# A change to a kernel

A Trainium2 kernel in Tile for eight cores. Each change is traced through the code before it is run; then its result is given, and at the end why.

## The inputs

From the reference program:

~~~python
kernel_name = 'mk_vit_tower_postln_d1_tok_img1024_r4_8a078d'
~~~

The reference program's inputs, by name, type and shape, before any split over the cores:

~~~text
x: bfloat16 [16, 3, 96, 96]
L0_tok_W: bfloat16 [768, 256]
L0_attn_ln1_g: bfloat16 [256]
L0_attn_ln1_b: bfloat16 [256]
L0_attn_Wqkv: bfloat16 [256, 768]
L0_attn_bqkv: bfloat16 [768]
L0_attn_Wo: bfloat16 [256, 256]
L0_attn_bo: bfloat16 [256]
L0_attn_ln2_g: bfloat16 [256]
L0_attn_ln2_b: bfloat16 [256]
L0_attn_W1: bfloat16 [256, 1024]
L0_attn_b1: bfloat16 [1024]
L0_attn_W2: bfloat16 [1024, 256]
L0_attn_b2: bfloat16 [256]
L0_ffn_W1: bfloat16 [8, 256, 1024]
L0_ffn_b1: bfloat16 [8, 1024]
L0_ffn_W2: bfloat16 [8, 1024, 256]
L0_ffn_b2: bfloat16 [8, 256]
L0_ffn_Wr: bfloat16 [256, 8]
L0_ffn_br: bfloat16 [8]
~~~

## The kernel

This version passes the check below.

~~~python
import numpy as np
import ml_dtypes
from concourse import bass, mybir
from concourse.libnrt import PhysicalAddress, get_dma_mask_from_physical, logical_to_physical_core_id
from concourse.masks import make_identity
BF = mybir.dt.bfloat16
F32 = mybir.dt.float32
U32 = mybir.dt.uint32
ACT = mybir.ActivationFunctionType
ALU = mybir.AluOpType
AX = mybir.AxisListType
EPS = 1e-5
GRP = [list(range(8))]
_PHYS = [logical_to_physical_core_id(lg, 0, trn_type="TRN2") for lg in range(128)]
PARTNER = {_PHYS[lg]: _PHYS[lg ^ 1] for lg in range(128)}
NEG = -1e30
def input_shard_spec():
    return {"x": (("core_a", "core_b", "hbm"), None, None, None)}
CL = {}
def _consts():
    parts = []
    off = 0
    def add(name, a):
        nonlocal off
        full = np.zeros((128, a.shape[1]), np.float32)
        full[: a.shape[0]] = a
        CL[name] = (off, a.shape[1])
        off += a.shape[1]
        parts.append(full)
    t = np.arange(72)
    n = t % 36
    b = t // 36
    p = np.arange(128)
    d = p % 16
    inv = 1.0 / 10000.0 ** (np.arange(0, 16, 2, dtype=np.float64) / 16)
    ang = n[None, :] * inv[d % 8][:, None]
    add("cos", np.cos(ang))
    add("sin", np.sin(ang) * np.where(d < 8, -1.0, 1.0)[:, None])
    k36 = np.arange(36)
    add("mS", np.where(k36[None, :] <= n[:, None], 0.0, NEG))
    add("mT", np.where((b[:, None] == b[None, :]) & (n[:, None] <= n[None, :]), 0.0, NEG))
    ip = np.zeros((72, 128))
    ip[t, b * 64 + n] = 1
    add("ip", ip)
    add("bs", p[:, None] // 64 == np.arange(2)[None, :])
    CL["wide"] = off
    add("hm", np.repeat(p[:, None] // 16 % 4 == np.arange(4)[None, :], 144, axis=1))
    d36 = np.zeros((128, 36))
    for bb in range(2):
        d36[bb * 64 + k36, k36] = -1
    add("d36", np.repeat(d36, 8, axis=1))
    CL["split"] = off
    add("io8", np.tile(np.arange(8), (128, 1)))
    add("one", np.ones((128, 1)))
    sl = np.arange(256)
    add("ers", np.tile((sl % 32) * 8 + sl // 32, (128, 1)))
    add("e40", np.tile((32 + np.arange(40)) * 8, (128, 1)))
    add("u8", (t[:, None] < t[None, :]) * 8.0)
    CL["blk"] = off
    add("blk0", (np.arange(4)[:, None] == np.arange(128)[None, :] // 32) * 1.0)
    CL["perm"] = off
    for hb in range(2):
        add(f"perm{hb}", np.tile(np.arange(8) ^ (4 * hb), (128, 1)))
    return np.concatenate(parts, axis=1).astype(ml_dtypes.bfloat16)
def kernel(tc, ins, outs):
    nc = tc.nc
    V, G, A, T, SY = nc.vector, nc.gpsimd, nc.scalar, nc.tensor, nc.sync
    out = outs[0]
    cdat = _consts()
    cdram = nc.inline_tensor(cdat, name="cst")
    from contextlib import ExitStack
    ET = mybir.EngineType
    with ExitStack() as es:
        es.enter_context(tc.manual_schedule(engines={ET.PE, ET.Activation, ET.DVE}))
        wp = es.enter_context(tc.tile_pool(name="wp", bufs=1))
        xr = wp.tile([96, 6, 96], BF, name="xr")
        for q_ in range(6):
            (SY, A, G)[q_ % 3].dma_start(out=xr[q_ * 16 : q_ * 16 + 16], in_=ins["x"][q_ // 3, q_ % 3].rearrange("(g p) w -> p g w", p=16))
        oall = [wp.tile([72, 4, 256], BF, name=f"oall{i}") for i in range(2)]
        zt = wp.tile([128, 512], BF, name="zt")
        V.memset(zt[:], 0.0)
        for i in range(2):
            V.memset(oall[i][:], 0.0)
        yd = wp.tile([128, 2, 2, 128], BF, name="yd")
        zrecv = wp.tile([128, 256], BF, name="zrecv")
        cc = es.enter_context(
            tc.collective(replica_groups=GRP, shared_outs=[oall[0][:], oall[1][:], yd[:], zrecv[:]], sems=4)
        )
        s1, s2, s3, s4 = cc.sems
        def to_partner(dst, src, sem):
            n_eng = 0
            for arm in tc.SwitchCoreId([ET.Pool], n=128):
                phys = PARTNER[arm.pa.phys]
                pa = PhysicalAddress.from_phys(phys)
                mask = get_dma_mask_from_physical(arm.pa.phys, phys)
                n_eng = bin(mask).count("1")
                cc.remote_dma(dst, src, remote_sem=sem, pid=pa.pnc, routing_id=pa.rid, dma_engine_mask=mask)
            cc.wait_inc(sem, n_eng, acquire=[dst])
        wt = wp.tile([96, 8, 256], BF, name="wt")
        idt = wp.tile([128, 128], BF, name="idt")
        make_identity(nc, idt[:])
        cst = wp.tile([128, CL["blk"]], BF, name="cst_sb")
        blk = wp.tile([128, 128], BF, name="blk")
        perm = wp.tile([72, 8], BF, name="perm")
        G.memset(blk[:], 0.0)
        wq = wp.tile([128, 2, 768], BF, name="wq")
        wo = wp.tile([128, 2, 256], BF, name="wo")
        w1 = wp.tile([128, 2, 1024], BF, name="w1")
        w2 = wp.tile([128, 8, 256], BF, name="w2")
        e1 = wp.tile([128, 8, 1024], BF, name="e1")
        e2 = wp.tile([128, 4, 8, 256], BF, name="e2")
        f1 = wp.tile([128, 2, 1024], BF, name="f1")
        f2 = wp.tile([128, 8, 256], BF, name="f2")
        b1t = wp.tile([128, 4, 128], BF, name="b1t")
        b2t = wp.tile([128, 256], BF, name="b2t")
        fb1 = wp.tile([8, 128], BF, name="fb1")
        fb2 = wp.tile([1, 256], BF, name="fb2")
        G.memset(b1t[:], 0.0)
        G.memset(b2t[:], 0.0)
        wr = wp.tile([128, 2, 8], BF, name="wr")
        rwa_ = wp.tile([128, 640], F32, name="rwa")
        rwb_ = wp.tile([128, 128], F32, name="rwb")
        rwc_ = wp.tile([128, 512], F32, name="rwc")
        V.memset(rwa_[:], 0.0)
        G.memset(rwb_[:], 0.0)
        G.memset(rwc_[:], 0.0)
        rwa, rwb, rwc = rwa_[:].bitcast(BF), rwb_[:].bitcast(BF), rwc_[:].bitcast(BF)
        RA = {"L0_attn_bqkv": 0, "L0_attn_ln1_g": 1, "L0_attn_ln1_b": 2, "L0_attn_ln2_g": 3, "L0_attn_ln2_b": 4}
        RB = {"L0_attn_bo": 0, "L0_attn_b2": 4}
        RC = {"L0_attn_b1": 3, "L0_ffn_br": 7}
        def C(nm, p=128):
            if nm == "I":
                return idt[0:p, :]
            o, w = CL[nm]
            return cst[0:p, o : o + w]
        def sel(i, n):
            return C("I")[:, i : i + 1].to_broadcast([128, n])
        def ld(eng, dst, src):
            eng.dma_start(out=dst, in_=src)
        def lr(eng, rw, i, key):
            src = ins[key]
            n = src.shape[-1]
            ld(eng, rw[i : i + 1, 0:n], src[0:1, :] if len(src.shape) == 2 else src[:].unsqueeze(0))
        sp = es.enter_context(tc.tile_pool(name="sp", bufs=1))
        ebase = sp.tile([72, 8], F32, name="ebase")
        epst = sp.tile([72, 1], F32, name="epst")
        G.memset(epst[:], EPS)
        G.memset(ebase[:], float(np.e))
        v17 = sp.tile([72, 16, 17], BF, name="v17")
        G.memset(v17[:], 1.0)
        qbf = sp.tile([128, 640], BF, name="qbf")
        G.memset(qbf[:, 576:640], 0.0)
        split = CL["split"]
        A.preload_act_table_set("natural_log_exp_and_others")
        ld(SY, wt[:], ins["L0_tok_W"].rearrange("(i q) h -> q i h", q=96))
        ld(SY, wq[:], ins["L0_attn_Wqkv"].rearrange("(k p) n -> p k n", p=128))
        def rows(*ks):
            for k_ in ks:
                lr(SY, *((rwb, RB[k_]) if k_ in RB else (rwc, RC[k_])), k_)
        pid = SY.partition_id()
        half = pid % 2
        for k_ in ("L0_attn_ln1_g", "L0_attn_ln1_b", "L0_attn_ln2_g", "L0_attn_ln2_b"):
            lr(SY, rwa, RA[k_], k_)
        ld(SY, cst[:, 0 : CL["wide"]], cdram[:, 0 : CL["wide"]])
        lr(SY, rwa, 0, "L0_attn_bqkv")
        ld(SY, cst[:, CL["wide"] : split], cdram[:, CL["wide"] : split])
        ld(SY, w1[:], ins["L0_attn_W1"].rearrange("(k p) n -> p k n", p=128))
        ld(SY, wo[:], ins["L0_attn_Wo"].rearrange("(k p) n -> p k n", p=128))
        def ew1(j):
            ld(SY, e1[:, 2 * j : 2 * j + 2, :], ins["L0_ffn_W1"][bass.ds(half * 4 + j, 1)].rearrange("e (k p) n -> p (e k) n", p=128))
        ld(SY, w2[:], ins["L0_attn_W2"].rearrange("(k p) n -> p k n", p=128))
        rows("L0_attn_bo", "L0_attn_b2")
        ew1(0)
        rows("L0_attn_b1", "L0_ffn_br")
        ew1(1)
        ld(SY, wr[:], ins["L0_ffn_Wr"].rearrange("(k p) n -> p k n", p=128))
        ld(SY, cst[0:72, split:], cdram[0:72, split : CL["blk"]])
        ew1(2)
        ld(SY, perm[:], cdram[0:72, bass.ds(half * 8 + CL["perm"], 8)])
        ld(SY, blk[0:4], cdram[0:4, CL["blk"] : CL["perm"]])
        ew1(3)
        ld(SY, b1t[0:8], ins["L0_ffn_b1"][bass.ds(half * 4, 4)].rearrange("e (f p) -> f e p", p=128))
        ld(SY, b2t[0:4], ins["L0_ffn_b2"][bass.ds(half * 4, 4), :])
        for j in range(4):
            ld(SY, e2[:, j], ins["L0_ffn_W2"][bass.ds(half * 4 + j, 1)].rearrange("e (f p) n -> p (e f) n", p=128))
        wsw = wp.tile([128, 2, 512], BF, name="wsw")
        sv = wq[:, :, 0:512].rearrange("p k (h x e) -> p k h x e", x=2, e=8)
        dv = wsw[:].rearrange("p k (h x e) -> p k h x e", x=2, e=8)
        for k in range(2):
            for x in range(2):
                G.tensor_copy(out=dv[:, k, :, x, :], in_=sv[:, k, :, 1 - x, :])
        bsv = rwa[0:1, 0:512].rearrange("p (h x e) -> p h x e", x=2, e=8)
        bdv = rwa[0:1, 768:1280].rearrange("p (h x e) -> p h x e", x=2, e=8)
        for x in range(2):
            G.tensor_copy(out=bdv[:, :, x, :], in_=bsv[:, :, 1 - x, :])
        hm_ = cst[:, CL["hm"][0] : CL["hm"][0] + 576].rearrange("p (j t) -> p j t", j=4)
        hf32 = sp.tile([128, 1], F32, name="hf32")
        G.tensor_copy(out=hf32[:], in_=hm_[:, 3, 0:1])
        d36x = cst[:, CL["d36"][0] : CL["d36"][0] + 288].rearrange("p (k h) -> p k h", h=8)
        ph1 = es.enter_context(ExitStack())
        px = ph1.enter_context(tc.psum_pool(name="px", bufs=1))
        ph2 = ExitStack()
        XX = px.tile([128, 1536], F32, name="XX")
        X1, X3 = XX[0:72, 320:576], XX[0:72, 832:1088]
        BA, BB, BC = (XX[:, i * 512 : i * 512 + 512] for i in range(3))
        CUT = 192
        jt = [BC[:, 64:512], True]
        def warm(*ns):
            ns = [min(n, jt[0].shape[-1]) for n in ns]
            return [T.matmul(jt[0][:, 0:n], zt[:, 0:128], zt[:, 0:n], start=jt[1], stop=True, skip_group_check=True) for n in ns]
        pools = [ph2.enter_context(tc.psum_pool(name="pp", bufs=5))]
        def ps(nm, shape, dt=F32):
            return pools[0].tile(shape, dt, name=nm, tag="ps")
        def loose(ws, rs):
            for w in ws:
                for r_ in rs:
                    tc.declare_no_dep(w.ins, r_.ins, reason="other PSUM banks")
        def lstats(i, xin, cut):
            st = sp.tile([72, 2, 6], F32, name=f"st{i}")
            return st, V.bn_stats(out=st[:, 0], in_=xin[:, 0:cut])
        def lnorm(i, xin, o, st, cut, table=None):
            mv = sp.tile([72, 2], F32, name=f"mv{i}")
            ve = sp.tile([72, 1], F32, name=f"ve{i}")
            rs = sp.tile([72, 1], F32, name=f"rs{i}")
            xc = sp.tile([72, 256], BF, name=f"xc{i}")
            if st is None:
                st = sp.tile([72, 1, 6], F32, name=f"st{i}")
            i1 = V.bn_stats(out=st[:, st.shape[1] - 1], in_=xin[:, cut:256])
            V.bn_aggr(out=mv[:], in_=st[:].rearrange("p a b -> p (a b)"))
            A.activation(out=ve[:], in_=mv[:, 1:2], func=ACT.Ln, bias=epst[:])
            A.activation(out=rs[:], in_=ve[:], func=ACT.Exp, scale=-0.5)
            if table:
                A.preload_act_table_set(table)
            i2 = V.tensor_scalar(out=xc[:], in0=xin, scalar1=mv[:, 0:1], scalar2=None, op0=ALU.subtract)
            V.tensor_scalar(out=o, in0=xc[:], scalar1=rs[:], scalar2=None, op0=ALU.mult)
            return [i1, i2]
        def transpose2(pt, src):
            for k in range(2):
                T.transpose(pt[k], src[:, k * 128 : k * 128 + 128], C("I", 72)[:, 0:72])
            return pt
        warm(*[512] * 8)
        xp = sp.tile([96, 16, 36], BF, name="xp")
        xsrc = xr[:].rearrange("p g (x w) -> p w g x", w=16)
        xdst = xp[:].rearrange("p w (g x) -> p w g x", g=6)
        V.tensor_copy(out=xdst[:, 0:9], in_=xsrc[:, 0:9])
        A.activation(out=xdst[:, 9:16], in_=xsrc[:, 9:16], func=ACT.Copy)
        xpf = xp[:].rearrange("p w s -> p (w s)")
        S = [sp.tile([96, 4, 72], BF, name=f"S{hf}") for hf in range(2)]
        for hf in range(2):
            pt = ps(f"ptx{hf}", [96, 288])
            for j in range(3):
                c0 = j * 192 + hf * 96
                T.matmul(pt[:].rearrange("p (r j) -> p j r", j=3)[:, j], xpf[:, c0 : c0 + 96], C("I", 96)[:, 0:96], start=(j == 0), stop=(j == 2), skip_group_check=True)
            src = pt[:].rearrange("p (n i) -> p i n", i=4)
            if hf == 0:
                V.tensor_copy(out=S[hf][:], in_=src)
            else:
                A.activation(out=S[hf][:], in_=src, func=ACT.Copy)
        warm(512)
        jt[1] = False
        head, tail = (0, CUT), (CUT, 256)
        def acc(dst, lhs, rhs, parts=(head, tail), start=False, stop=False):
            return [T.matmul(dst[:, a:b], lhs, rhs[:, a:b], start=start, stop=stop, skip_group_check=True) for a, b in parts]
        def embed(dst, part, start=False, ks=(0, 2, 4, 6, 1, 3, 5, 7)):
            res = []
            for i in ks:
                res += acc(dst, S[i % 2][:, i // 2, :], wt[:, i, :], (part,), start=(start and i == 0))
            return res
        embed(X1, head, True)
        st1, rd = lstats(1, X1, CUT)
        loose(embed(X1, tail, True), [rd])
        cp1 = ps("cp1", [128, 8])
        cols1 = sp.tile([128, 8], F32, name="cols1")
        bcol = sp.tile([128, 2], BF, name="bcol")
        w1s = wp.tile([128, 2, 1024], BF, name="w1s")
        n1 = sp.tile([72, 256], BF, name="n1")
        rds = [rd] + lnorm(1, X1, n1[:], st1, CUT)
        loose(embed(X3, tail, True) + embed(X3, tail) + warm(448), rds)
        for i in range(2):
            for k in range(2):
                T.matmul(cp1[:, 2 * i + k : 2 * i + k + 1], rwa[:, k * 128 : k * 128 + 128], sel(i + 1, 1), start=True, stop=True)
                T.matmul(cp1[:, 4 + 2 * i + k : 5 + 2 * i + k], rwa[:, k * 128 : k * 128 + 128], sel(i + 3, 1), start=True, stop=True)
        embed(X3, head, ks=(0, 2, 4, 6, 1))
        qk = ps("qk", [128, 4, 72])
        sw = ps("sw", [128, 4, 72])
        pt1 = transpose2([ps(f"pt1{k}", [128, 72], BF)[:] for k in range(2)], n1)
        for dst, o in ((qk, 0), (sw, 768)):
            for c in range(4):
                T.matmul(dst[:, c], rwa[:, o + c * 128 : o + c * 128 + 128], sel(0, 72), start=(c == 0), stop=False, skip_group_check=True)
        V.tensor_copy(out=cols1[:], in_=cp1[:])
        G.tensor_copy(out=bcol[:], in_=cols1[:, 6:8])
        for k in range(2):
            G.tensor_scalar(out=w1s[:, k], in0=w1[:, k], scalar1=cols1[:, 4 + k : 5 + k], scalar2=None, op0=ALU.mult)
        nT = sp.tile([128, 2, 72], BF, name="nT")
        V.tensor_scalar(out=nT[:, 0], in0=pt1[0], scalar1=cols1[:, 0:1], scalar2=cols1[:, 2:3], op0=ALU.mult, op1=ALU.add)
        A.activation(out=nT[:, 1], in_=pt1[1], func=ACT.Identity, scale=cols1[:, 1:2], bias=cols1[:, 3:4])
        for dst, w in ((qk, wq), (sw, wsw)):
            for k in range(2):
                for c in range(4):
                    T.matmul(dst[:, c], w[:, k, c * 128 : c * 128 + 128], nT[:, k], start=False, stop=(k == 1), skip_group_check=True)
        vps = ps("vps", [72, 256])
        T.matmul(vps[:], sel(0, 72), rwa[:, 512:768], start=True, stop=False)
        for k in range(2):
            T.matmul(vps[:], nT[:, k], wq[:, k, 512:768], start=False, stop=(k == 1))
        t1 = sp.tile([128, 4, 72], BF, name="t1")
        t2 = sp.tile([128, 4, 72], BF, name="t2")
        r = sp.tile([128, 4, 72], BF, name="r")
        cosb = C("cos").unsqueeze(1).to_broadcast([128, 4, 72])
        sinb = C("sin").unsqueeze(1).to_broadcast([128, 4, 72])
        V.tensor_tensor(out=t1[:], in0=qk[:], in1=cosb, op=ALU.mult)
        V.tensor_tensor(out=t2[:], in0=sw[:], in1=sinb, op=ALU.mult)
        V.tensor_tensor(out=r[:], in0=t1[:], in1=t2[:], op=ALU.add)
        A.activation(out=v17[:, :, 0:16], in_=vps[:].rearrange("p (h d) -> p h d", d=16), func=ACT.Copy)
        V.tensor_tensor(out=qbf[:, 0:432].rearrange("p (j t) -> p j t", j=3),
                        in0=r[:, 0:2].rearrange("p c t -> p (c t)").unsqueeze(1).to_broadcast([128, 3, 144]), in1=hm_[:, 0:3], op=ALU.mult)
        A.activation(out=qbf[:, 432:576], in_=r[:, 0:2].rearrange("p c t -> p (c t)"), func=ACT.Copy, scale=hf32[:])
        qb = qbf[:, 0:576].rearrange("p (j c b q) -> p c b j q", j=4, c=2, b=2)
        m = sp.tile([128, 16], BF, name="m")
        md = sp.tile([128, 2, 36, 8], BF, name="md")
        scs = []
        for c in range(2):
            sc = ps(f"sc{c}", [128, 8, 36])
            scs.append(sc)
            T.matmul(sc[:], C("ip", 72), C("mS", 72).unsqueeze(1).to_broadcast([72, 8, 36]), start=True, stop=False,
                     skip_group_check=True)
        sTs = [ps(f"sT{g}", [72, 2, 4, 36]) for g in range(4)]
        def sT_mask(g):
            T.matmul(sTs[g][:], C("I", 72)[:, 0:72], C("mT", 72).rearrange("p (b q) -> p b q", b=2).unsqueeze(2).to_broadcast([72, 2, 4, 36]),
                     start=True, stop=False, skip_group_check=True)
        def sT_main(g):
            p0 = g % 2 * 64
            T.matmul(sTs[g][:], r[p0 : p0 + 64, 2 + g // 2, :], qb[p0 : p0 + 64, g // 2], start=False, stop=False, skip_group_check=True)
        for g in range(3):
            sT_mask(g)
        embed(X3, head, ks=(0, 2, 4, 6))
        for u in range(2):
            sc = scs[u]
            for j in range(4):
                for c in range(2):
                    for b in range(2):
                        q0 = j * 144 + c * 72 + b * 36
                        T.matmul(sc[b * 64 : b * 64 + 64, c * 4 + j, :], qbf[u * 64 : u * 64 + 64, q0 : q0 + 64],
                                 r[u * 64 : u * 64 + 64, 2 + c, b * 36 : b * 36 + 36], start=False, stop=True, skip_group_check=True)
        for u in range(2):
            V.tensor_reduce(out=m[:, u * 8 : u * 8 + 8], in_=scs[u][:], axis=AX.X, op=ALU.max)
            V.tensor_tensor(out=md[:, u], in0=d36x, in1=m[:, u * 8 : u * 8 + 8].unsqueeze(1).to_broadcast([128, 36, 8]), op=ALU.mult)
        for g in range(3):
            sT_main(g)
        embed(X3, head, ks=(1, 3))
        sT_mask(3)
        sT_main(3)
        pT = sp.tile([72, 16, 72], BF, name="pT")
        for g in (0, 2, 1, 3):
            for b in range(2):
                T.matmul(sTs[g][:, b], C("bs")[:, b : b + 1].to_broadcast([128, 72]),
                         md[:, g % 2, :, (g // 2) * 4 : (g // 2) * 4 + 4].rearrange("p j h -> p h j"), start=False, stop=True, skip_group_check=True)
            A.activation(out=pT[:, g * 4 : g * 4 + 4].rearrange("p h (b q) -> p b h q", b=2), in_=sTs[g][:], func=ACT.Exp, scale=0.25)
        acc(X1, sel(0, 72), rwb[:, 0:256])
        on = sp.tile([72, 256], BF, name="on")
        onv = on[:].rearrange("p (c u h d) -> p u c h d", c=2, u=2, d=16)
        for u in range(2):
            ops_ = ps(f"ops{u}", [72, 8, 17])
            for i in range(8):
                hh = i // 4 * 8 + u * 4 + i % 4
                T.matmul(ops_[:, i, :], pT[:, hh, :], v17[:, hh, :], start=True, stop=True)
            acc(X3, sel(4 * u, 72), rwb[:, 0:256])
            if u == 0:
                embed(X3, head, ks=(5, 7))
            rz = sp.tile([72, 8], F32, name=f"rz{u}")
            V.reciprocal(out=rz[:], in_=ops_[:, :, 16])
            V.tensor_tensor(out=onv[:, u], in0=ops_[:, :, 0:16].rearrange("p (c h) d -> p c h d", c=2),
                            in1=rz[:].rearrange("p (c h) -> p c h", c=2).unsqueeze(3).to_broadcast([72, 2, 4, 16]), op=ALU.mult)
        embed(X3, head, ks=(3, 5, 7))
        warm(448)
        ph2.close()
        pb = ph1.enter_context(tc.psum_pool(name="pb", bufs=1, reuse_waits="tile"))
        hps = [pb.tile([128, 8, 64], F32, name=f"hps{g}") for g in range(4)]
        pools[0] = ph1.enter_context(tc.psum_pool(name="pc", bufs=1, reuse_waits="tile"))
        jt[:] = hps[3][:].rearrange("p f s -> p (f s)"), True
        pto = transpose2([ps("pto", [128, 72], BF)[:], hps[0][:].rearrange("p f s -> p (f s)").bitcast(BF)[:, 0:72]], on)
        warm(256)
        oT = sp.tile([128, 2, 72], BF, name="oT")
        V.tensor_copy(out=oT[:, 0], in_=pto[0])
        A.activation(out=oT[:, 1], in_=pto[1], func=ACT.Copy)
        for k in range(2):
            acc(X1, oT[:, k], wo[:, k, :], stop=(k == 1))
        def bias_h(g):
            T.matmul(hps[g][:], b1t[:, g, :], C("I")[:, 0:8].unsqueeze(2).to_broadcast([128, 8, 64]),
                     start=True, stop=False, skip_group_check=True)
        warm(512)
        gps = [hps[g][:].rearrange("p f s -> p (f s)")[:, 0:144].rearrange("p (f t) -> p f t", f=2) for g in range(4)]
        for f in range(8):
            T.matmul(gps[f // 2][:, f % 2], rwc[:, f * 128 : f * 128 + 128], sel(3, 72), start=(f % 2 == 0), stop=False, skip_group_check=True)
            for k in range(2):
                T.matmul(gps[f // 2][:, f % 2], w1[:, k, f * 128 : f * 128 + 128], bcol[:, k : k + 1].to_broadcast([128, 72]),
                         start=False, stop=False, skip_group_check=True)
        n2 = sp.tile([72, 256], BF, name="n2")
        lnorm(2, X1, n2[:], None, 0, "gelu_and_others")
        for k in range(2):
            acc(X3, oT[:, k], wo[:, k, :])
        pt2 = ps("pt2", [128, 2, 72], BF)
        transpose2([pt2[:, 0], pt2[:, 1]], n2)
        mT = sp.tile([128, 2, 72], BF, name="mT")
        V.tensor_copy(out=mT[:], in_=pt2[:])
        gT = sp.tile([128, 8, 72], BF, name="gT")
        for g in range(4):
            for k in range(2):
                for f in (2 * g, 2 * g + 1):
                    T.matmul(gps[g][:, f % 2], w1s[:, k, f * 128 : f * 128 + 128], mT[:, k], start=False, stop=(k == 1), skip_group_check=True)
            A.activation(out=gT[:, g * 2 : g * 2 + 2], in_=gps[g], func=ACT.Gelu)
        for part in (head, tail):
            for f in range(8):
                ws = acc(X3, gT[:, f], w2[:, f, :], (part,), stop=(f == 7))
                if part == tail:
                    loose(ws, [rd])
            if part == head:
                st3, rd = lstats(3, X3, CUT)
        A.preload_act_table_set("natural_log_exp_and_others")
        yb = sp.tile([72, 256], BF, name="yb")
        rds = [rd] + lnorm(3, X3, yb[:], st3, CUT, "gelu_and_others")
        for g in range(4):
            bias_h(g)
        jt[0] = BA
        loose(warm(512, 512), rds)
        pt3 = ps("pt3", [128, 2, 72], BF)
        for k in range(2):
            T.transpose(pt3[:, k, :], yb[:, k * 128 : k * 128 + 128], C("I", 72)[:, 0:72])
        yT = sp.tile([128, 2, 72], BF, name="yT")
        V.tensor_copy(out=yT[:], in_=pt3[:])
        lps = BA[0:72, 0:8]
        jt[0] = BC
        loose([T.matmul(lps, sel(7, 72), rwc[:, 0:8], start=True, stop=False)], rds)
        warm(512, 256)
        for k in range(2):
            T.matmul(lps, yT[:, k], wr[:, k, :], start=False, stop=(k == 1))
        mx = sp.tile([72, 8], F32, name="mx")
        ix = sp.tile([72, 8], U32, name="ix")
        rl = [V.max(out=mx[:], in_=lps)]
        rl.append(V.max_index(out=ix[:], in_max=mx[:], in_values=lps))
        oh = sp.tile([72, 8], BF, name="oh")
        V.tensor_tensor(out=oh[:], in0=perm[:], in1=ix[:, 0:1].to_broadcast([72, 8]), op=ALU.is_equal)
        ld_ = sp.tile([72, 8], F32, name="ld_")
        rl.append(V.tensor_scalar(out=ld_[:], in0=lps, scalar1=mx[:, 0:1], scalar2=None, op0=ALU.subtract))
        ex = sp.tile([72, 8], F32, name="ex")
        rps = ps("rps", [72, 8])
        T.matmul(rps[:], C("I", 72)[:, 0:72], C("io8", 72), start=True, stop=False)
        loose(warm(512, 512, 256), rl)
        T.matmul(rps[:], C("u8", 72), oh[:], start=False, stop=True)
        op_ = BA[:, 16:24]
        T.matmul(op_, C("one", 72)[:, 0:1].to_broadcast([72, 128]), oh[:], start=True, stop=True)
        sj = sp.tile([72, 8], F32, name="sj")
        sl = sp.tile([72, 1], F32, name="sl")
        V.tensor_tensor_reduce(out=sj[:], in0=oh[:], in1=rps[:], scale=1.0, scalar=0.0, op0=ALU.mult, op1=ALU.add, accum_out=sl[:])
        loose(warm(512, 512), rl)
        P = sp.tile([72, 256], BF, name="P")
        V.tensor_scalar(out=P[:], in0=C("ers", 72), scalar1=sl[:, 0:1], scalar2=None, op0=ALU.is_equal)
        zbk = [BB, BC]
        gt = sp.tile([72, 1], F32, name="gt")
        ysend = sp.tile([128, 2, 128], BF, name="ysend")
        gE = sp.tile([128, 4, 8, 64], BF, name="gE")
        zs = sp.tile([128, 2, 256], BF, name="zs")
        Pg = sp.tile([72, 256], BF, name="Pg")
        PgT = sp.tile([128, 2, 72], BF, name="PgT")
        keys = sp.tile([1, 8], F32, name="keys")
        kmx = sp.tile([1, 8], F32, name="kmx")
        kix = sp.tile([1, 8], U32, name="kix")
        top = sp.tile([1, 8], mybir.dt.int32, name="top")
        gix = sp.tile([1, 8], mybir.dt.int32, name="gix")
        def w1mm(j, fs):
            for f in fs:
                for k in range(2):
                    T.matmul(hps[j][:, f].rearrange("p (s n) -> p s n", s=2), e1[:, 2 * j + k, f * 128 : f * 128 + 128],
                             yd[:, :, k, j * 32 : j * 32 + 32], start=False, stop=(k == 1), skip_group_check=True)
        def w2mm(g, z, c0, before=()):
            n = z.shape[-1]
            for f in range(8):
                for j in range(4):
                    i_ = T.matmul(z[32 * j : 32 * j + 32, :], gE[:, j, f, 32 * g : 32 * g + 32], e2[:, j, f, c0 : c0 + n],
                             start=False, stop=(f == 7), skip_group_check=True)
                    loose([i_], before)
            return [V.tensor_copy(out=zs[:, g, c0 : c0 + n], in_=z)]
        ws = [T.matmul(zbk[k][:, 0:128], yb[:, k * 128 : k * 128 + 128], P[:, 128:256], start=True, stop=True) for k in range(2)]
        dl = ps("dl", [128, 2, 128])
        for k in range(2):
            T.matmul(dl[:, k], yb[:, k * 128 : k * 128 + 128], P[:, 0:128], start=True, stop=True)
        rd = V.tensor_copy(out=ysend[:, 0], in_=zbk[0][:, 0:128])
        loose([rd], ws[1:])
        loose([A.activation(out=ysend[:, 1], in_=zbk[1][:, 0:128], func=ACT.Copy)], [rd])
        to_partner(yd[:, 1], ysend[:], s1)
        V.tensor_copy(out=yd[:, 0], in_=dl[:])
        warm(512)
        cut = 160
        fps = XX[0:72, 512 - cut : 768 - cut]
        zps = [BC[:, 0:cut], BB[:, 128 : 384 - cut], ps("zl", [128, cut])[:], hps[0][:].rearrange("p f s -> p (f s)")[:, 128 : 384 - cut]]
        def bias_z(z, c0):
            T.matmul(z, blk[:], b2t[:, c0 : c0 + z.shape[-1]], start=True, stop=False, skip_group_check=True)
        for i in range(3):
            bias_z(zps[i], i % 2 * cut)
        lhead, ltail = (0, cut), (cut, 256)
        acc(fps, C("I", 72)[:, 0:72], yb, (lhead,), start=True)
        acc(fps, C("I", 72)[:, 0:72], yb, (ltail,))
        G.tensor_tensor(out=ex[:], in0=ebase[:], in1=ld_[:], op=ALU.pow)
        V.scalar_tensor_tensor(out=keys[:], in0=op_[0:1], scalar=8.0, in1=perm[0:1], op0=ALU.mult, op1=ALU.add)
        V.max(out=kmx[:], in_=keys[:])
        V.tensor_copy(out=top[:], in_=kmx[:])
        V.max_index(out=kix[:], in_max=kmx[:], in_values=keys[:])
        V.tensor_scalar(out=gix[:], in0=top[:], scalar1=7, scalar2=None, op0=ALU.bitwise_and)
        es_ = sp.tile([72, 1], F32, name="es_")
        V.tensor_reduce(out=es_[:], in_=ex[:], axis=AX.X, op=ALU.add)
        V.reciprocal(out=gt[:], in_=es_[:])
        V.tensor_scalar(out=Pg[:], in0=P[:], scalar1=gt[:], scalar2=None, op0=ALU.mult)
        lo, hi = range(4), range(4, 8)
        for fs in (lo, hi):
            for j in range(4):
                w1mm(j, fs)
                A.activation(out=gE[:, j, fs[0] : fs[0] + 4], in_=hps[j][:, fs[0] : fs[0] + 4], func=ACT.Gelu)
        ptp = hps[0][:].rearrange("p f s -> p (f s)").bitcast(BF)[:, 0:144].rearrange("p (g t) -> p g t", g=2)
        for g in range(2):
            T.transpose(ptp[:, g, :], Pg[:, g * 128 : g * 128 + 128], C("I", 72)[:, 0:72])
        bias_z(zps[3], cut)
        V.tensor_copy(out=PgT[:], in_=ptp)
        spare = hps[2][:].rearrange("p f s -> p (f s)")
        topv = nc.values_load(top[0:1, 0:1], engines=[ET.PE, ET.Activation, ET.DVE], min_val=0, max_val=583,
                              skip_runtime_bounds_check_because="the value is only compared")
        w2mm(1, zps[1], cut, w2mm(1, zps[0], 0))
        to_partner(zrecv[:], zs[:, 1], s2)
        sv_, sp_, sa_, sd_ = (tc.alloc_semaphore(n) for n in ("ovf_v", "ovf_p", "ovf_a", "ovf_d"))
        sle = sp.tile([72, 1], F32, name="sle")
        P2 = sp.tile([72, 40], BF, name="P2")
        Pg2 = sp.tile([72, 40], BF, name="Pg2")
        yd2 = sp.tile([128, 2, 40], BF, name="yd2")
        gE2 = sp.tile([128, 8, 40], BF, name="gE2")
        zs2 = sp.tile([40, 256], BF, name="zs2")
        PgT2 = sp.tile([40, 72], BF, name="PgT2")
        ob = sp.tile([72, 256], BF, name="ob")
        def last(tag):
            A.preload_act_table_set("natural_log_exp_and_others")
            for h in range(2):
                w2mm(0, zps[2 + h], cut * h)
            acc(fps, PgT[:, 1, :], zrecv, (lhead,))
            acc(fps, PgT[:, 0, :], zs[:, 0, :], (lhead,), stop=True)
            st, rd_ = lstats(tag, fps, cut)
            ws_ = acc(fps, PgT[:, 1, :], zrecv, (ltail,)) + acc(fps, PgT[:, 0, :], zs[:, 0, :], (ltail,), stop=True)
            loose(ws_, [rd_])
            lnorm(tag, fps, ob[:], st, cut)
        with tc.If(topv <= 263, preferred_fallthrough_block=True) as cmp:
            last(4)
        with cmp.Else():
            evs = [nc.values_load(kix[0:1, r : r + 1], engines=[ET.DVE], min_val=0, max_val=7) for r in range(2)]
            gvs = [nc.values_load(gix[0:1, r : r + 1], engines=[ET.Activation], min_val=0, max_val=7) for r in range(2)]
            with tc.tile_critical(name="ovf", sync_engine=ET.PE):
                cnt = {"v": 0, "p": 0, "a": 0, "d": 0}
                sems = {"v": sv_, "p": sp_, "a": sa_, "d": sd_}
                def done(k, inst, by=1):
                    inst.then_inc(sems[k], by)
                    cnt[k] += by
                def wait(eng, k):
                    eng.wait_ge(sems[k], cnt[k])
                pj = spare.bitcast(BF)
                hp2 = spare[:, 0:320].rearrange("p (f s) -> p f s", f=8)
                for r in range(2):
                    ev, gv = evs[r], gvs[r]
                    if r:
                        wait(A, "p")
                    for dst, src in (
                        (f1[:], ins["L0_ffn_W1"][bass.ds(gv, 1)].rearrange("e (k p) n -> p (e k) n", p=128)),
                        (f2[:], ins["L0_ffn_W2"][bass.ds(gv, 1)].rearrange("e (f p) n -> p (e f) n", p=128)),
                        (fb1[:], ins["L0_ffn_b1"][bass.ds(gv, 1)].rearrange("e (f p) -> (e f) p", p=128)),
                        (fb2[:], ins["L0_ffn_b2"][bass.ds(gv, 1), :]),
                    ):
                        done("d", A.dma_start(out=dst, in_=src), 16)
                    done("v", V.tensor_tensor(out=sle[:], in0=sl[:], in1=C("io8", 72)[:, bass.ds(ev, 1)], op=ALU.subtract))
                    wait(V, "v")
                    done("v", V.tensor_scalar(out=P2[:], in0=C("e40", 72), scalar1=sle[:], scalar2=None, op0=ALU.is_equal))
                    wait(V, "v")
                    done("v", V.tensor_scalar(out=Pg2[:], in0=P2[:], scalar1=gt[:], scalar2=None, op0=ALU.mult))
                    wait(T, "v")
                    for k in range(2):
                        i_ = T.matmul(spare[:, k * 40 : k * 40 + 40], yb[:, k * 128 : k * 128 + 128], P2[:], start=True, stop=True,
                                      skip_group_check=True)
                    done("p", i_)
                    wait(V, "p")
                    done("v", V.tensor_copy(out=yd2[:].rearrange("p k s -> p (k s)"), in_=spare[:, 0:80]))
                    wait(T, "v")
                    done("p", T.transpose(pj[0:40, 0:72], Pg2[:], C("I", 72)[:, 0:72]))
                    wait(V, "p")
                    done("v", V.tensor_copy(out=PgT2[:], in_=pj[0:40, 0:72]))
                    wait(T, "v")
                    wait(T, "d")
                    T.matmul(hp2, fb1[:], C("I", 8)[:, 0:8].unsqueeze(2).to_broadcast([8, 8, 40]),
                             start=True, stop=False, skip_group_check=True)
                    for f in range(8):
                        for k in range(2):
                            i_ = T.matmul(hp2[:, f], f1[:, k, f * 128 : f * 128 + 128],
                                          yd2[:, k], start=False, stop=(k == 1), skip_group_check=True)
                    done("p", i_)
                    wait(A, "p")
                    done("a", A.activation(out=gE2[:], in_=hp2, func=ACT.Gelu))
                    wait(T, "a")
                    wait(T, "v")
                    T.matmul(spare[0:40, 0:256], C("one", 1)[:, 0:1].to_broadcast([1, 40]), fb2[:], start=True, stop=False,
                             skip_group_check=True)
                    for f in range(8):
                        i_ = T.matmul(spare[0:40, 0:256], gE2[:, f], f2[:, f, :], start=False,
                                      stop=(f == 7), skip_group_check=True)
                    done("p", i_)
                    wait(V, "p")
                    done("v", V.tensor_copy(out=zs2[:], in_=spare[0:40, 0:256]))
                    wait(T, "v")
                    for a_, b_ in (lhead, ltail):
                        i_ = T.matmul(fps[:, a_:b_], PgT2[:], zs2[:, a_:b_], start=False, stop=False, skip_group_check=True)
                    done("p", i_)
                    wait(V, "p")
            last(5)
        for arm in tc.SwitchCoreId([ET.Pool]):
            rank = arm.logical % 8
            peers = [logical_to_physical_core_id(arm.logical - rank + r, arm.node_id_4, trn_type="TRN2") for r in range(8)]
            pa = PhysicalAddress.from_phys(peers[0], node_id=arm.node_id_4)
            masks = [get_dma_mask_from_physical(p_, peers[0]) for p_ in peers]
            hf = rank // 4
            cc.remote_dma(oall[hf][:, rank % 4, :], ob[:], remote_sem=(s3, s4)[hf], pid=pa.pnc, routing_id=pa.rid, dma_engine_mask=masks[rank])
            if rank == 0:
                for i in range(2):
                    cc.wait_inc((s3, s4)[i], sum(bin(m_).count("1") for m_ in masks[4 * i : 4 * i + 4]), acquire=[oall[i][:]])
        for i in range(2):
            SY.dma_start(out=out.rearrange("b n d -> (b n) d").rearrange("(r t) d -> t r d", t=72)[:, 4 * i : 4 * i + 4], in_=oall[i][:])
~~~

## The check

Each version is built for the chip and then run in the instruction-level simulator with its race detector on. The run must end, and the outputs must be finite and agree with the reference within bounds. A version can fail by a data race, a semaphore race, a deadlock, NaN or inf, wrong values, a read of memory that it has not written, or a refusal by the build. The simulator fills memory that was never written with NaN and refuses most reads of bytes that still belong to an earlier tile. Tile gives a tile its slot at its first write; tiles of one tag take their slots in the order in which the code first writes them, while other ready work may be reordered; a deadlock over slots is found when the kernel is built.

## Change 1, to the kernel above

~~~diff
--- before.py
+++ after.py
@@ -388,33 +388,43 @@
             T.matmul(hps[g][:], b1t[:, g, :], C("I")[:, 0:8].unsqueeze(2).to_broadcast([128, 8, 64]),
                      start=True, stop=False, skip_group_check=True)
         warm(512)
-        gps = [hps[g][:].rearrange("p f s -> p (f s)")[:, 0:144].rearrange("p (f t) -> p f t", f=2) for g in range(4)]
-        for f in range(8):
-            T.matmul(gps[f // 2][:, f % 2], rwc[:, f * 128 : f * 128 + 128], sel(3, 72), start=(f % 2 == 0), stop=False, skip_group_check=True)
-            for k in range(2):
-                T.matmul(gps[f // 2][:, f % 2], w1[:, k, f * 128 : f * 128 + 128], bcol[:, k : k + 1].to_broadcast([128, 72]),
-                         start=False, stop=False, skip_group_check=True)
+        gbk = [hps[g][:].rearrange("p f s -> p (f s)") for g in range(4)]
+        gps = [BA[:, 0:72].unsqueeze(1)] + [gbk[i][:, 0 : 72 * n].rearrange("p (f t) -> p f t", t=72) for i, n in enumerate((1, 2, 2, 2))]
+        gfs = [(0,), (1,), (2, 3), (4, 5), (6, 7)]
+        def bias_g(g):
+            for q_, f in enumerate(gfs[g]):
+                T.matmul(gps[g][:, q_], rwc[:, f * 128 : f * 128 + 128], sel(3, 72), start=(q_ == 0), stop=False, skip_group_check=True)
+                for k in range(2):
+                    T.matmul(gps[g][:, q_], w1[:, k, f * 128 : f * 128 + 128], bcol[:, k : k + 1].to_broadcast([128, 72]),
+                             start=False, stop=False, skip_group_check=True)
+        for g in range(1, 5):
+            bias_g(g)
         n2 = sp.tile([72, 256], BF, name="n2")
         lnorm(2, X1, n2[:], None, 0, "gelu_and_others")
         for k in range(2):
             acc(X3, oT[:, k], wo[:, k, :])
+        bias_g(0)
         pt2 = ps("pt2", [128, 2, 72], BF)
         transpose2([pt2[:, 0], pt2[:, 1]], n2)
         mT = sp.tile([128, 2, 72], BF, name="mT")
         V.tensor_copy(out=mT[:], in_=pt2[:])
         gT = sp.tile([128, 8, 72], BF, name="gT")
-        for g in range(4):
+        for g, fs in enumerate(gfs):
             for k in range(2):
-                for f in (2 * g, 2 * g + 1):
-                    T.matmul(gps[g][:, f % 2], w1s[:, k, f * 128 : f * 128 + 128], mT[:, k], start=False, stop=(k == 1), skip_group_check=True)
-            A.activation(out=gT[:, g * 2 : g * 2 + 2], in_=gps[g], func=ACT.Gelu)
+                for q_, f in enumerate(fs):
+                    T.matmul(gps[g][:, q_], w1s[:, k, f * 128 : f * 128 + 128], mT[:, k], start=False, stop=(k == 1), skip_group_check=True)
+            rg = A.activation(out=gT[:, fs[0] : fs[0] + len(fs)], in_=gps[g], func=ACT.Gelu)
+            if g == 0:
+                rg0 = rg
         for part in (head, tail):
             for f in range(8):
                 ws = acc(X3, gT[:, f], w2[:, f, :], (part,), stop=(f == 7))
+                loose(ws, [rg0])
                 if part == tail:
                     loose(ws, [rd])
             if part == head:
                 st3, rd = lstats(3, X3, CUT)
+                loose([rd], [rg0])
         A.preload_act_table_set("natural_log_exp_and_others")
         yb = sp.tile([72, 256], BF, name="yb")
         rds = [rd] + lnorm(3, X3, yb[:], st3, CUT, "gelu_and_others")
~~~

### Trace

1. Hunk contents, in order.
 - `gps` goes from four groups of two `f` blocks, all in `hps`, to five groups. `gps[0]` is `BA[:, 0:72].unsqueeze(1)` in `XX`. `gps[1]` to `gps[4]` lie in `hps[0]` to `hps[3]` with 1, 2, 2, 2 blocks. `gfs` lists their `f` indices.
 - The bias matmuls move into `bias_g(g)`. Groups 1 to 4 are seeded before `lnorm(2, ...)`, and group 0 after `acc(X3, oT...)`.
 - The gelu loop runs over `gfs`, and group 0's activation is kept as `rg0`.
 - `loose(ws, [rg0])` is added for each `f` in both parts, and `loose([rd], [rg0])` after the head statistics.

2. Shapes and indices. `gps[0]` is [128, 1, 72]. For i=0 with n=1, `gbk[0][:, 0:72]` becomes [128, 1, 72]. For i=1..3 the view is 0:144, giving [128, 2, 72]. The outputs `gT[:, fs[0] : fs[0] + len(fs)]` are 0:1, 1:2, 2:4, 4:6, 6:8, so all eight blocks are written once. Each input matches its output in shape. Closed.

3. Banks of `XX`. A bank holds 512 fp32, so `BA` is columns 0 to 511, `BB` 512 to 1023 and `BC` 1024 to 1535. `X1` is 320:576: its head occupies 320 to 511 in `BA` and its tail 512 to 575 in `BB`. `X3` is 832:1088: its head occupies 832 to 1023 in `BB` and its tail 1024 to 1087 in `BC`. `gps[0]` takes columns 0 to 71 of `BA`, so it shares no byte with `X1` but does share its bank.

4. Does `bias_g(0)` damage `X1`? Its first matmul has `start=(q_ == 0)`, which is True. The Trainium skill's PSUM page says that such a matmul clears the written-bits of the whole bank in the quadrants it writes, and no data. The last accumulation into `X1` is `acc(X1, oT[:, k], wo[:, k, :], stop=(k == 1))`, earlier on the same engine. After it `X1` is only read, by `bn_stats` and by the subtract in `lnorm(2, X1, ...)`. Its values survive. Later users of that bank, `warm(512, 512)` with `jt[1]` True, `lps`, `op_` and `fps`, start afresh. Closed.

5. Does `bias_g(0)` collide with the VectorE reads of `X1` in bank `BA`? It is traced after `lnorm(2, ...)`, whose two instructions read `XX`. No `loose` names this pair, because the returned list of `lnorm(2, ...)` is discarded. The ordinary same-bank dependency therefore holds. `tensor_scalar` into `xc` does not wait on the new matmuls, so no cycle arises. Closed.

6. Accumulation within the groups. Group 0 has one block: `rwc` with start True, then two `w1` matmuls and two `w1s` matmuls with start False, all to columns 0 to 71. Group 1 does the same in `hps[0]`. Groups 2 to 4 start at `q_ == 0`, and the second block meets clear bits and overwrites, as disjoint columns permit. Between `bias_g(0)` and the `w1s` matmuls of group 0 nothing else starts a group in `BA`; `acc(X3, ...)` writes `BB` and `BC`, and `pt2` is a tile of the `pc` pool. Closed.

7. `hps[0]` also held `pto[1]`, a bf16 view of columns that overlap 0:72. It is read by `A.activation(out=oT[:, 1], in_=pto[1], ...)` before `bias_g(1)` writes there. That order is a tracked dependency on an unloosened pair. Closed.

8. What does `loose(ws, [rg0])` remove? `loose` calls `tc.declare_no_dep(w.ins, r_.ins, reason="other PSUM banks")`. The arguments are two instructions; no tensor or tile is named. For the PSUM side the reason is true: `rg0` reads `BA`, head matmuls write `BB`, tail matmuls write `BC`. The question is whether some pair also has a dependency through another tensor.

9. Pair f=0, head. `ws = acc(X3, gT[:, f], w2[:, f, :], (part,), ...)` with f=0 reads `gT[:, 0]` in SBUF as its stationary operand. The writer of those bytes is the activation with g=0 and `fs == (0,)`, output `gT[:, 0:1]`. That is `rg0` itself, kept by `if g == 0: rg0 = rg`. The declaration thus names exactly the producer and consumer of `gT[:, 0]`, a true read-after-write, and calls them independent.

10. Could another edge still order them? In program order TensorE runs the five groups of `w1s` matmuls, then f=0 of the head. In the loop the groups' matmuls write `BA` and `hps[0]` to `hps[3]`, and read `w1s` and `mT`. Group 0 precedes `rg0`. Groups 1 to 4 write banks that `rg0` does not read, and their own gelus come after their matmuls. None of these makes TensorE wait for ScalarE at or past `rg0`. `mT` is written by VectorE, `w2` by a DMA.

11. Later trips. f=1 reads `gT[:, 1]`, written by the second activation, whose edge stands. ScalarE's queue is FIFO, so that wait implies `rg0` for every following matmul. f=4 and f=7 wait for the activations of groups 3 and 4. The tail f=0 pair is loosened too, but follows the head f=7 wait on TensorE. Only the head f=0 matmul is exposed, and it is issued before any of those waits.

12. Do engines order this by themselves? The Trainium skill's overview says that the engines run in parallel and synchronise only through semaphores, so with the edge dropped nothing orders ScalarE's write before TensorE's load of `gT[:, 0]`. About fourteen small matmuls lie between, which may hide the gap in time, but that is timing and no ordering. The weight load can also be pulled ahead of running matmuls, according to the tensor engine page.

13. Is the existing usage of the same nature? `loose(ws, [rd])` pairs tail matmuls with `bn_stats` of the head: the matmuls read `gT` and `w2`, and `rd` writes `st3`. `w2mm` pairs matmuls with an earlier `zs` copy they do not read. Those pairs share only `XX` or PSUM, so they do not carry a true data edge. The new f=0 pair differs. The body of `declare_no_dep` is not printed; its signature offers nothing that would confine it to PSUM.

14. `loose([rd], [rg0])`: `rd` reads `X3` head in `BB` and writes `st3`; `rg0` reads `BA` and writes `gT`. No shared bytes or bank, and `rd` follows the head f=7 matmul anyway. Closed.

15. After the loop, `loose(warm(512, 512), rds)` writes `BA`, where `rg0` read. `rds` does not contain `rg0`, so that edge remains, and TensorE has already waited on later ScalarE work. Closed.

16. Weighing. Shapes, banks, flags and the new seeding order hold up. The fault is the dropped edge between `rg0` and the f=0 head matmul, which leaves a ScalarE write and a TensorE read of `gT[:, 0]` unordered on every schedule. The race detector should report it before any value is compared. The remaining doubt is whether `declare_no_dep` keeps edges through SBUF. The forecast is a data race.

Verdict before the run: it fails with a data race (chance of passing: 17 in 100).

### Result

The version failed with a data race.

~~~text
concourse.bass_interp.WorkerRaceCondition: Worker process crashed during simulation: 1 (exit code 1), 2 (exit code 1), 3 (exit code 1), 4 (exit code 1), 5 (exit code 1), 6 (exit code 1), 7 (exit code 1), 8 (exit code 1)
Worker 1 raised bass_rust.RaceCondition: Single-core race (core 0)
READ(gT_524) without proper synchronization with prior op WRITE(gT_524) which is Activation instruction #17, but this READ is only synchronized with Activation instructions through #16.
Prior Instruction I-527 : ACT Activation wait:S[PE_88]>=214 out=[dt.bfloat16@gT_524_set:[[576, 128], [1, 72]]] in=[dt.float32@XX_204_set:[[1536, 128], [1, 72]], 0, 1, 0] func=ActivationFunctionType.Gelu  update:S[Activation_88]++1 layer=timed_kernel
Current Instruction I-2410 :  PE Ldweights in=[dt.bfloat16@gT_524_set:[[576, 128], [1, 72]]] tile_size=(128, 128) tile_position=(0, 0)  layer=timed_kernel
Prior Instruction Traceback:
File "kernel.py", line 416, in kernel
rg = A.activation(out=gT[:, fs[0] : fs[0] + len(fs)], in_=gps[g], func=ACT.Gelu)
Current Instruction Traceback:
File "kernel.py", line 421, in kernel
ws = acc(X3, gT[:, f], w2[:, f, :], (part,), stop=(f == 7))
File "kernel.py", line 263, in acc
return [T.matmul(dst[:, a:b], lhs, rhs[:, a:b], start=start, stop=stop, skip_group_check=True) for a, b in parts]
~~~

## Trying a fix

Step 9 found this fault: I-527 is `rg0`, Activation instruction #17, writing `gT_524`; I-2410 is the Ldweights reading block 0, synchronized only through #16. The repair must keep that edge wherever `f` is 0, in head and tail, and may loosen the other blocks.

~~~diff
--- before.py
+++ after.py
@@ -420,5 +420,6 @@
             for f in range(8):
                 ws = acc(X3, gT[:, f], w2[:, f, :], (part,), stop=(f == 7))
-                loose(ws, [rg0])
+                if f:
+                    loose(ws, [rg0])
                 if part == tail:
                     loose(ws, [rd])
~~~

With `f` equal to 0 the matmul keeps its dependency on `rg0`, so its weight load waits for #17. Blocks 1 to 7 read bytes that `rg0` does not write, in other `XX` banks, and follow that wait. `loose([rd], [rg0])` drops no data edge. The patch adds no tile or semaphore. What remains is a second fault hidden behind the race, perhaps in the reseeded `BA` bank, whose order and flags recount cleanly. Chance of passing: 92 in 100.

The patched version passed the check.

The pass confirms that keeping the `rg0` edge at `f=0` cures the race, with the five groups and the `BA` seed intact; the patched version was not run on a chip. "in head and tail" asks for more than is needed: the head wait already covers the tail. Nothing valid is given up, but the remaining `loose(ws, [rg0])` calls free nothing, as `TensorE` has waited for `rg0` by then. No other place needs mending.

## Why change 1 failed

`tc.declare_no_dep` names two instructions and no tensor, so a reason that holds in PSUM, "other PSUM banks", does not keep a true edge through SBUF. The message shows this for the dropped edge. For the chip the rule comes from the Trainium skill's overview: engines run in parallel and order each other only through semaphores. Before the change no `loose` named the first gelu, so its edge through `gT` stood. A chip has no ordering here either and could load stale weights; whether the intervening matmuls would hide it is not run.

The trace in hindsight. Step 9 decided it; steps 10 and 11 hold in finding no other edge before the head read and in leaving the tail read covered by an earlier wait.

Step 12's count, "About fourteen small matmuls lie between", holds: after group 0's two `w1s` matmuls, groups 1 to 4 issue 2, 4, 4 and 4, which is exactly 14.

Steps 13 and 16 left open whether `declare_no_dep` keeps SBUF edges, its body being unprinted; the message settles that it did not for this pair. The patched version keeps the five groups and the bias seed in `BA`, so its pass bears out steps 3 to 7 in the simulator.

To carry over. When a change declares two instructions independent because their PSUM banks differ, check every other operand of the pair, SBUF included, for bytes that one of the two writes and the other reads or writes, trip by trip over the loop.
